# A change to a kernel

A Trainium2 kernel in raw Bass. Each change is traced through the code before it is run; then its result is given, and at the end why.

## The inputs

From the reference program:

~~~python
kernel_name = 'mk_conv_preact_d2_conv_nhwc64_e7ce08'
_drawn_inputs = setup_inputs
def setup_inputs(seed: int = 0):
    np.random.seed(seed)
    _w = jnp.asarray
    def _rec_inputs():
        import jax
        import jax.numpy as jnp
        _gk = jax.random.key(seed)
        x = -0.000125 + 0.9999 * jax.random.normal(jax.random.fold_in(_gk, 1), (8, 256, 256, 64), jnp.float32)
        return x
    x = _rec_inputs()
    def _L0_conv_setup():
        import jax, jax.numpy as jnp
        import numpy as np
        MODES = 12
        IN_C = 64
        OUT_C = 64
        key = jax.random.key(seed)
        k1, k2, k3 = jax.random.split(key, 3)
        x = jax.random.normal(k1, (8, 256, 256, IN_C), dtype=jnp.float32)
        w_real = jax.random.normal(k2, (IN_C, OUT_C, MODES, MODES), dtype=jnp.float32) * 0.01
        w_imag = jax.random.normal(k3, (IN_C, OUT_C, MODES, MODES), dtype=jnp.float32) * 0.01
        return {'x': x, 'w_real': w_real, 'w_imag': w_imag}
    _L0_conv_all = _L0_conv_setup()
    _L0_conv_in = {k: v for k, v in _L0_conv_all.items() if k in ('w_real', 'w_imag', )}
    del _L0_conv_all
    def _L1_conv_setup():
        import jax, jax.numpy as jnp
        import numpy as np
        M0F, M0B, M1 = (16, 16, 17)
        key = jax.random.key(seed)
        k1, k2, k3 = jax.random.split(key, 3)
        X = jax.random.normal(k1, (16, 128, 128, 64), dtype=jnp.float32)
        kernel_re = jax.random.uniform(k2, (32, 17, 64, 64), dtype=jnp.float32)
        kernel_im = jax.random.uniform(k3, (32, 17, 64, 64), dtype=jnp.float32)
        return {'X': X, 'kernel_re': kernel_re, 'kernel_im': kernel_im}
    _L1_conv_all = _L1_conv_setup()
    _L1_conv_in = {k: v for k, v in _L1_conv_all.items() if k in ('kernel_re', 'kernel_im', )}
    del _L1_conv_all
    return {
        "x": x,
        "L0_conv_w_real": _L0_conv_in["w_real"],
        "L0_conv_w_imag": _L0_conv_in["w_imag"],
        "L1_conv_kernel_re": _L1_conv_in["kernel_re"],
        "L1_conv_kernel_im": _L1_conv_in["kernel_im"],
    }
def setup_inputs(seed=0):
    import zlib
    import numpy as np
    out = dict(_drawn_inputs(seed))
    spreads = {}
    factors = {'L0_conv_w_real': 4.281, 'L0_conv_w_imag': 4.268}
    for name, (base, spread) in spreads.items():
        noise = np.random.default_rng([zlib.crc32(name.encode()), seed]).standard_normal(out[name].shape)
        drawn = base * np.exp(spread * noise) if base else spread * noise
        out[name] = jnp.asarray(drawn.astype(out[name].dtype))
    for name, factor in factors.items():
        out[name] = (out[name] * factor).astype(out[name].dtype)
    return out
~~~

## The kernel

This version passes the check below. Parts that the changes do not touch are left out, as marked.

~~~python
from contextlib import ExitStack
import numpy as np
import concourse.bass as bass
from concourse import mybir
F32 = mybir.dt.float32
F32R = mybir.dt.float32r
ALU = mybir.AluOpType
ACT = mybir.ActivationFunctionType
AX = mybir.AxisListType
B, H, W, C = 8, 256, 256, 64
P = 128
HT = H // P
WF, WH = 2, W // 2
M0 = 12
MR, NR = 17, 17
MX = 2 * (MR - 1)
MODES = MX * NR
NPIX = H * W
G = C // 2
EPS = 1e-5
SLOTS = 8
WS = WH // SLOTS
SLOT = HT * WF * WS * C
WT = 8
TILES = WH // WT
HB = 2 * MR
NE, NO = NR // 2 + 1, NR // 2
CG = 4
GROUPS = C // CG
BANK = 512
CHUNK = 16
CHUNKS = MODES // CHUNK
KG = CHUNK // 4
QG = 8
QGROUPS = -(-HB // QG)
PIECES = SLOTS // 2
PW = 2 * WS
ZG = BANK // (WF * PW)
ZGROUPS = C // ZG
FT = SLOTS * HT * WF * 2
PT = FT // PIECES
LOW = 64
SPLIT = LOW + HB
def columns(names_widths):
    at, out = 0, {}
    for name, width in names_widths:
        out[name] = (at, width)
        at += width
    return out, at
EARLY, EARLY_W = columns([("rows", HT * WF * 2 * HB), ("even", 2 * NE), ("odd", 2 * NO), ("turn", P), ("flip", P),
# ... lines 51 to 53 left out
STEPS = ["group_sums", "mean0", "meansq_x", "mean0_sq", "var0", "inv0", "dc0", "staged0", "staged0_dc", "y0_a", "y0_b",
         "seed_n0", "seed", "yh", "yh_dc", "cross", "cross_yh", "add_modes", "add_conj", "quad", "dquad", "mean1",
         "var1_part", "mean1_sq", "var1", "inv1", "inv1n", "dc1"]
AFTER = {name: i + 1 for i, name in enumerate(STEPS)}
LATE, LATE_W = columns([("ident", P)])
BACK, BACK_W = columns([("rows_high", HT * P), ("rows_low", HT * P), ("cols_high", W), ("cols_low", W)])
def rounded(a):
    bits = np.asarray(a, np.float32).view(np.uint32).astype(np.uint64)
    return ((bits + 0x7FF + ((bits >> 12) & 1)) & 0xFFFFF000).astype(np.uint32).view(np.float32).astype(np.float64)
def constants():
    early, late = np.zeros((P, EARLY_W)), np.zeros((P, LATE_W))
    def put(t, where, name, value, row=0):
        a, w = where[name]
        value = value.reshape(value.shape[0], -1)
        t[row:row + value.shape[0], a:a + value.shape[1]] = value
# ... lines 69 to 90 left out
    put(early, EARLY, "spread", np.tile(np.kron(np.eye(G), np.ones((1, 2))), (1, 2)) / (2 * NPIX))
# ... lines 92 to 101 left out
        high = rounded(value)
# ... lines 103 to 106 left out
def spectral_layers(nc, x, w_re, w_im, k_re, k_im, early_c, late_c, back_c, out):
    ctx = ExitStack()
    with ctx:
        def sem(name):
            return ctx.enter_context(nc.semaphore(name))
        place = [1152]
        def sb(name, width, dtype=F32, at=None):
            here = place[0] if at is None else at
            if at is None:
                place[0] += -(-width * 4 // 32) * 32
            return nc.alloc_sbuf_tensor_at(name, [P, width], dtype, offset=here)
        ring = sb("ring", SLOTS * SLOT)
        xm_at = place[0]
        xm = sb("xm", MODES * B)
        qs = sb("qs", C * HB, F32R, at=xm_at)
        arena_at = place[0]
        arena = sb("arena", MODES * 2 * B + 2 * WF * PW * C)
        z = sb("z", 2 * WF * PW * C, F32R, at=arena_at + MODES * 2 * B * 4)
        early = sb("early", EARLY_W)
        late = sb("late", LATE_W)
        back = sb("back", BACK_W, F32R)
        small = sb("small", 16 * B)
        banks = ctx.enter_context(nc.psum_tensor("banks", [P, 8, BANK], F32))
        def const(name, rows=P):
            t, where = (early, EARLY) if name in EARLY else (late, LATE)
            a, w = where[name]
            return t[0:rows, a:a + w]
        def split(name, a=0, w=None):
            at, width = BACK[name]
            return back[0:SPLIT, at + a:at + a + (w or width)]
        xs = ring[:, :].rearrange("p (s ht wf w c) -> p s ht wf w c", s=SLOTS, ht=HT, wf=WF, w=WS)
        xpos = ring[:, :].rearrange("p (hf pos g two) -> p hf g pos two", hf=2, g=G, two=2)
        xmv = xm[:, :].rearrange("p (m n b) -> p m n b", n=NR, b=B)
        def part(a, w, rows=P):
            return arena[0:rows, a:a + w], a + w
        rows_f, at = part(0, C * WH, 2 * HB)
        rows_t, at = part(at, 2 * HB * C)
        cols_f, at = part(at, 2 * MR * NR)
        bn, at = part(at, 2 * G * 6)
        sqa, at = part(at, 2 * G * 2)
        sqb, at = part(at, 2 * G * 2)
        sumsq, at = part(at, B * G)
# ... lines 149 to 159 left out
        xs0, at0x = part(at0, L0 * 2 * B)
        y0, at1 = part(at0x, L0 * 2 * B, C)
        yh, at1 = part(at1, L0 * B)
        tmp, at1 = part(at1, L0 * B)
        w0v = w0.rearrange("p (o f) -> p o f", f=L0)
        xs0v = xs0.rearrange("p (m n v b) -> p m n v b", m=M0, n=M0, v=2)
        xs0f = xs0.rearrange("p (f v b) -> p f v b", v=2, b=B)
        y0v = y0.rearrange("p (m n vb) -> p m n vb", m=M0, n=M0)
        y0f = y0.rearrange("p (f v b) -> p f v b", v=2, b=B)
        res, atr = part(0, MODES * 2 * B, C)
        assert atr <= at0
        raw, at2 = part(at0, 2 * CHUNK * C)
        assert at2 <= at0x
        raw2, at3 = part(at0x, 2 * CHUNK * C)
        kt, at3 = part(at3, 2 * CHUNK * C)
        assert at3 <= at1
        xst, at3 = part(at1, 2 * CHUNK * 2 * B)
        assert at3 <= arena.shape[1]
        rawv = raw.rearrange("p (k g ri e j) -> p k g ri e j", k=2, g=KG, ri=2, e=2)
        raw2v = raw2.rearrange("p (k g e rj) -> p k g e rj", k=2, g=KG, e=2)
        ktv = kt.rearrange("p (k f i) -> p k f i", k=2, f=CHUNK)
        xstv = xst.rearrange("p (k f v b) -> p k f v b", k=2, f=CHUNK, v=2)
        resv = res.rearrange("p (m n v b) -> p m n v b", n=NR, v=2, b=B)
        resf = res.rearrange("p (f vb) -> p f vb", vb=2 * B)
        tb = early[0:C, 0:HB * 2 * NR].rearrange("o (m r q n) -> o m r q n", m=MR, r=2, q=2)
        tbf = early[0:C, 0:HB * 2 * NR].rearrange("o (k nb) -> o k nb", k=HB)
        qsv = qs[:, :].rearrange("nb (o k) -> nb o k", k=HB)
        zv = z[:, :].rearrange("p (j wf w o) -> p j wf w o", j=2, wf=WF, w=PW)
        zg_view = z[:, :].rearrange("p (j x o) -> p j o x", j=2, o=C)
        def vec(i, rows=P):
            return small[0:rows, i * B:(i + 1) * B]
# ... lines 191 to 196 left out
        turned, turn_stored = sem("turned"), sem("turn_stored")
        cols_done, cols_stored = sem("cols_done"), sem("cols_stored")
        modes_done, modes_stored = sem("modes_done"), sem("modes_stored")
        stats_done, stat_step, sumsq_done = sem("stats_done"), sem("stat_step"), sem("sumsq_done")
        w0_loaded = sem("w0_loaded")
        pe_mix, act_mix, dve_mix = sem("pe_mix"), sem("act_mix"), sem("dve_mix")
        y0_done, y0_stored = sem("y0_done"), sem("y0_stored")
        res_cleared = sem("res_cleared")
        k_loaded = [sem(f"k_loaded{i}") for i in range(2)]
        regrouped_act, regrouped_dve = sem("regrouped_act"), sem("regrouped_dve")
        kt_done, kt_act, kt_dve = sem("kt_done"), sem("kt_act"), sem("kt_dve")
        staged, turned_done, turned_stored = sem("staged"), sem("turned_done"), sem("turned_stored")
        mixed, summed = sem("mixed"), sem("summed")
        split_ready, tb_cleared, tb_minus = sem("split_ready"), sem("tb_cleared"), sem("tb_minus")
        tb_ready, q_done, q_high, q_low = sem("tb_ready"), sem("q_done"), sem("q_high"), sem("q_low")
        z_done, z_high, z_low = sem("z_done"), sem("z_high"), sem("z_low")
        field_done, added = sem("field_done"), sem("added")
        stored = [sem(f"stored{s}") for s in range(SLOTS)]
        x_dram = x.rearrange("b (ht p) (wf s w) c -> b s ht p wf (w c)", p=P, wf=WF, s=SLOTS)
        out_dram = out.rearrange("b (ht p) (wf s w) c -> b s ht p wf (w c)", p=P, wf=WF, s=SLOTS)
        k_dram = [k.rearrange("x y i j -> (x y i j)").rearrange("(k g p ej) -> k p g ej", g=KG, p=P, ej=2 * C)
                  for k in (k_re, k_im)]
        block = ctx.enter_context(nc.Block())
        @block.sync
        def _(sp):
            sp.dma_start(early[:, :], early_c).then_inc(consts_loaded, 16)
            sp.dma_start(late[:, :], late_c).then_inc(consts_loaded, 16)
            sp.dma_start(back_raw, back_c).then_inc(back_loaded, 16)
            def load_x(b, s):
                for ht in range(HT):
                    src = x_dram[bass.ds(b, 1), s, ht].rearrange("b p wf n -> p (b wf) n")
                    sp.dma_start(xs[:, s, ht].rearrange("p wf w c -> p wf (w c)"), src).then_inc(x_loaded[s], 16)
            for s in range(SLOTS):
                load_x(0, s)
            with sp.Fori(1, B) as b:
                for s in range(SLOTS):
                    sp.wait_ge(rows_done, (b - 1) * TILES + 2 * s + 2)
                    if s % 4 == 0:
                        sp.wait_ge(stats_done, (b - 1) * TILES + 2 * s + 2)
                    load_x(b, s)
            sp.wait_ge(cols_done, B)
            sp.wait_ge(turned, B * GROUPS)
            sp.dma_start(w0v[0:C], w_re.rearrange("c o m n -> c o (m n)")).then_inc(w0_loaded, 16)
            sp.dma_start(w0v[C:P], w_im.rearrange("c o m n -> c o (m n)")).then_inc(w0_loaded, 16)
            def load_k(k, i):
                for ri in range(2):
                    src = k_dram[ri][k] if isinstance(k, int) else \
                        k_dram[ri][bass.ds(k, 1)].rearrange("k p g ej -> p (k g) ej")
                    sp.dma_start(rawv[:, i, :, ri].rearrange("p g e j -> p g (e j)"), src).then_inc(k_loaded[i], 16)
            sp.wait_ge(y0_done, 5)
            load_k(0, 0)
            load_k(1, 1)
            with sp.Fori(1, CHUNKS // 2) as kk:
                for i in range(2):
                    sp.wait_ge(regrouped_act, (kk - 1) * 2 + i + 1)
                    sp.wait_ge(regrouped_dve, (kk - 1) * 2 + i + 1)
                    load_k(2 * kk + i, i)
            def write_out(b, s, k):
                sp.wait_ge(added, k * FT + (s + 1) * (FT // SLOTS))
                for ht in range(HT):
                    dst = out_dram[bass.ds(b, 1), s, ht].rearrange("b p wf n -> p (b wf) n")
                    sp.dma_start(dst, xs[:, s, ht].rearrange("p wf w c -> p wf (w c)")).then_inc(stored[s], 16)
            def image(k, b, again):
                for s in range(SLOTS):
                    write_out(b, s, k)
                    if again and s >= 2:
                        sp.wait_ge(stored[s - 2], k * 32 + 32)
                        load_x(k, s - 2)
                if again:
                    for s in (SLOTS - 2, SLOTS - 1):
                        sp.wait_ge(stored[s], k * 32 + 32)
                        load_x(k, s)
            image(0, B - 1, True)
# ... lines 270 to 272 left out
            for s in range(SLOTS):
                sp.wait_ge(stored[s], B * 32)
        @block.tensor
        def _(pe):
            row_basis = const("rows").rearrange("p (ht wf k) -> p ht wf k", ht=HT, wf=WF)
            def row_product(b, t, i):
                ht, wf = i // WF, i % WF
                if i == 0:
                    pe.wait_ge(x_loaded[t // 2], b * 32 + 32)
                    if not (isinstance(b, int) and b == 0 and t < 4):
                        pe.wait_ge(rows_stored, b * TILES + t - 3)
                last = nc.tensor.matmul(banks[0:2 * HB, t % 4], row_basis[:, ht, wf],
                                        xs[:, t // 2, ht, wf, (t % 2) * WT:(t % 2 + 1) * WT, :],
                                        start=(i == 0), stop=(i == HT * WF - 1))
                if i == HT * WF - 1:
                    last.then_inc(rows_done, 1)
            def turn_group(b, g, first):
                if g == 0:
# ... lines 291 to 297 left out
                for j in range(CG):
                    last = nc.tensor.transpose(banks[:, 4 + g % 2, j * 2 * HB:(j + 1) * 2 * HB],
                                               rows_f[:, g * CG + j, :], const("ident")[0:2 * HB, 0:2 * HB])
                last.then_inc(turned, 1)
            def column_mode(b, i, first):
                if i == 0:
                    pe.wait_ge(turn_stored, b * GROUPS + GROUPS)
                    if not first:
                        pe.wait_ge(cols_stored, b * 2)
                odd, m = i // MR, i % MR
                name, width = (("even", 2 * NE), ("odd", 2 * NO))[odd]
                last = nc.tensor.matmul(banks[:, 6 + odd, m * width:(m + 1) * width],
                                        rows_t[:, i * 2 * C:(i + 1) * 2 * C], const(name), start=True, stop=True)
                if i == 2 * MR - 1:
                    last.then_inc(cols_done, 1)
            def complex_modes(b):
                pe.wait_ge(cols_stored, b * 2 + 2)
                for minus, mats in ((0, ("ident", "turn")), (1, ("flip", "flipturn"))):
                    for q in range(2):
                        src = cols_fv[:, q, 16:0:-1, :] if minus else cols_fv[:, q, 0:16, :]
                        last = nc.tensor.matmul(banks[:, 4 + minus, 0:MODES // 2], const(mats[q]), src,
                                                start=(q == 0), stop=(q == 1))
                    last.then_inc(modes_done, 1)
            pe.wait_ge(consts_loaded, 32)
            for t in range(TILES):
# ... lines 323 to 349 left out
            for b in range(B):
                last = nc.tensor.matmul(banks[0:G, 6, b:b + 1], sumsqv[:, b, :], const("ones"), start=True, stop=True)
            last.then_inc(pe_mix, 1)
            pe.wait_ge(modes_stored, 2 * B)
            nc.tensor.matmul(banks[:, 7, 0:B], const("pair_top"), xm[:, 0:B], start=True, stop=True)
# ... lines 355 to 359 left out
                nc.tensor.matmul(banks[:, t, 0:48 * B], const("minus_j"), xs0f[:, t * 48:(t + 1) * 48, 0, :],
                                 start=True, stop=True).then_inc(pe_mix, 1)
            pe.wait_ge(w0_loaded, 32)
            for f in range(L0):
                if f % 48 == 0:
                    pe.wait_ge(act_mix, 2 + f // 48)
                last = nc.tensor.matmul(banks[0:C, 3 + f // 32, (f % 32) * 2 * B:(f % 32 + 1) * 2 * B],
                                        w0v[:, :, f], xs0f[:, f], start=True, stop=True)
                if f % 32 == 31 or f == L0 - 1:
                    last.then_inc(y0_done, 1)
            pe.wait_ge(y0_stored, 3)
            pe.wait_ge(dve_mix, AFTER["y0_b"])
            for t in range(3):
                for v, name in enumerate(("place_re", "place_im")):
                    nc.tensor.matmul(banks[:, t, 0:48 * B], const(name, C), y0f[:, t * 48:(t + 1) * 48, v, :],
                                     start=(v == 0), stop=(v == 1))
            for v, name in enumerate(("place_re", "place_conj")):
                last = nc.tensor.matmul(banks[:, 3, 0:(M0 - 1) * B], const(name, C),
                                        y0v[:, M0 - 1:0:-1, 0, v * B:(v + 1) * B], start=(v == 0), stop=(v == 1))
            last.then_inc(pe_mix, 1)
            pe.wait_ge(dve_mix, AFTER["dquad"])
            nc.tensor.matmul(banks[:, 4, 0:B], const("pair_top"), xm[:, 0:B], start=True, stop=True)
            nc.tensor.matmul(banks[:, 4, B:2 * B], const("pair"), dquad, start=True, stop=True).then_inc(pe_mix, 1)
            def prepare(k, i, reused):
                pe.wait_ge(regrouped_act, k + 1)
                pe.wait_ge(regrouped_dve, k + 1)
                if reused:
                    pe.wait_ge(kt_act, k - 1)
                    pe.wait_ge(kt_dve, k - 1)
                for e in range(2):
                    for g in range(KG):
                        last = nc.tensor.transpose(banks[:, 2 * i + e, g * P:(g + 1) * P], raw2v[:, i, g, e, :],
                                                   const("ident"))
                    last.then_inc(kt_done, 1)
                pe.wait_ge(staged, k + 1)
                if reused:
                    pe.wait_ge(turned_stored, k - 1)
                nc.tensor.matmul(banks[:, 4 + i, 0:CHUNK * B], const("minus_j"), xstv[:, i, :, 0, :],
                                 start=True, stop=True).then_inc(turned_done, 1)
            def mix(k, i, reused):
                pe.wait_ge(kt_act, k + 1)
                pe.wait_ge(kt_dve, k + 1)
                pe.wait_ge(turned_stored, k + 1)
                if reused:
                    pe.wait_ge(summed, k - 1)
                for f in range(CHUNK):
                    last = nc.tensor.matmul(banks[0:C, 6 + i, f * 2 * B:(f + 1) * 2 * B], ktv[:, i, f], xstv[:, i, f],
                                            start=True, stop=True)
                last.then_inc(mixed, 1)
            prepare(0, 0, False)
            prepare(1, 1, False)
            mix(0, 0, False)
            prepare(2, 0, True)
            mix(1, 1, False)
            with pe.Fori(1, CHUNKS // 2 - 1) as kk:
                prepare(2 * kk + 1, 1, True)
                mix(2 * kk, 0, True)
                prepare(2 * kk + 2, 0, True)
                mix(2 * kk + 1, 1, True)
            prepare(CHUNKS - 1, 1, True)
            mix(CHUNKS - 2, 0, True)
            mix(CHUNKS - 1, 1, True)
            def inverse(k, first):
                pe.wait_ge(tb_ready, k + 1)
                for j in range(QGROUPS):
                    if not (first and j < 2):
                        pe.wait_ge(q_low, k * QGROUPS + j - 1)
                    a = j * QG * 2 * NR
                    last = nc.tensor.matmul(banks[:, j % 2, 0:C], early[0:C, a:a + P], const("ident")[0:C, 0:C],
                                            start=True, stop=True)
                    for c in range(1, min(QG, HB - j * QG)):
                        last = nc.tensor.transpose(banks[0:2 * NR, j % 2, c * C:(c + 1) * C], tbf[:, j * QG + c, :],
                                                   const("ident")[0:C, 0:C])
                    last.then_inc(q_done, 1)
                pe.wait_ge(q_low, k * QGROUPS + QGROUPS)
                if first:
                    pe.wait_ge(pads_cleared, 2)
                    pe.wait_ge(split_ready, 1)
                def columns_piece(j):
                    for zg in range(ZGROUPS):
                        n = j * ZGROUPS + zg
                        if not (first and n < 2):
                            pe.wait_ge(z_low, k * PIECES * ZGROUPS + n - 1)
                        for c in range(ZG):
                            for part in ("high", "low"):
                                where = split("cols_" + part).rearrange("nb (wf w) -> nb wf w", wf=WF)
                                last = nc.tensor.matmul(banks[0:HB, 2 + zg % 2, c * WF * PW:(c + 1) * WF * PW],
                                                        qsv[0:SPLIT, zg * ZG + c, :], where[:, :, j * PW:(j + 1) * PW],
                                                        start=(part == "high"), stop=(part == "low"))
                        last.then_inc(z_done, 1)
                def rows_piece(j):
                    pe.wait_ge(z_low, k * PIECES * ZGROUPS + (j + 1) * ZGROUPS)
                    for t in range(j * PT, (j + 1) * PT):
                        s, ht, wf, wh = t // 8, t // 4 % 2, t // 2 % 2, t % 2
                        if not (first and t < 4):
                            pe.wait_ge(added, k * FT + t - 3)
                        w_at = s % 2 * WS + wh * WT
                        for part in ("high", "low"):
                            last = nc.tensor.matmul(banks[:, 4 + t % 4, :], split("rows_" + part, ht * P, P),
                                                    zv[0:SPLIT, j % 2, wf, w_at:w_at + WT, :],
                                                    start=(part == "high"), stop=(part == "low"))
                        last.then_inc(field_done, 1)
                columns_piece(0)
                for j in range(PIECES):
                    if j + 1 < PIECES:
                        columns_piece(j + 1)
                    rows_piece(j)
# ... lines 467 to 470 left out
        def _(act):
            def store_rows(b, t, reused):
                act.wait_ge(rows_done, b * TILES + t + 1)
                if reused and t == 0:
                    act.wait_ge(turned, b * GROUPS)
                nc.scalar.copy(rows_f[:, :, t * WT:(t + 1) * WT].rearrange("k c w -> k w c"),
                               banks[0:2 * HB, t % 4, :].rearrange("k (w c) -> k w c", c=C)).then_inc(rows_stored, 1)
            def store_turned(b, g, reused):
                act.wait_ge(turned, b * GROUPS + g + 1)
                if reused and g == 0:
                    act.wait_ge(cols_done, b)
                nc.scalar.copy(rows_tv[:, :, g * CG:(g + 1) * CG].rearrange("w k c -> w c k"),
                               banks[:, 4 + g % 2, 0:CG * 2 * HB].rearrange("w (c k) -> w c k", c=CG)
                               ).then_inc(turn_stored, 1)
            def store_columns(b, reused):
                act.wait_ge(cols_done, b + 1)
                if reused:
                    act.wait_ge(modes_done, 2 * b)
                for odd, n in ((0, NE), (1, NO)):
                    nc.scalar.copy(cols_fv[:, :, :, odd::2].rearrange("p q m n -> p m q n"),
                                   banks[:, 6 + odd, 0:MR * 2 * n].rearrange("p (m q n) -> p m q n", m=MR, q=2)
                                   ).then_inc(cols_stored, 1)
            def store_modes(b):
                act.wait_ge(modes_done, 2 * b + 2)
                for minus in range(2):
                    dst = xm[:, :].rearrange("p (f b) -> p f b", b=B)[:, minus * MODES // 2:(minus + 1) * MODES // 2,
                                                                     bass.ds(b, 1)]
                    nc.scalar.copy(dst, banks[:, 4 + minus, 0:MODES // 2].rearrange("p (f b) -> p f b", b=1)
                                   ).then_inc(modes_stored, 1)
            act.wait_ge(back_loaded, 16)
            nc.scalar.copy(back[:, :], back_raw).then_inc(split_ready, 1)
            for t in range(TILES):
                store_rows(0, t, False)
            def forward(b, first):
                for g in range(GROUPS):
                    store_turned(b - 1, g, not first)
                for t in range(11):
                    store_rows(b, t, True)
                store_columns(b - 1, not first)
                for t in range(11, 13):
                    store_rows(b, t, True)
                store_modes(b - 1)
                for t in range(13, TILES):
                    store_rows(b, t, True)
# ... lines 515 to 520 left out
            store_modes(B - 1)
            act.wait_ge(dve_mix, AFTER["var0"])
            nc.scalar.activation(std0, var0, ACT.Sqrt, bias=const("eps")).then_inc(act_mix, 1)
            for t in range(3):
                act.wait_ge(pe_mix, 3 + t)
                nc.scalar.copy(xs0f[:, t * 48:(t + 1) * 48, 1, :],
                               banks[:, t, 0:48 * B].rearrange("p (f b) -> p f b", b=B)).then_inc(act_mix, 1)
            for t, n in ((0, 32), (2, 32), (4, 16)):
                act.wait_ge(y0_done, t + 1)
                nc.scalar.copy(y0[:, t * BANK:t * BANK + n * 2 * B], banks[0:C, 3 + t, 0:n * 2 * B]
                               ).then_inc(y0_stored, 1)
            act.wait_ge(dve_mix, AFTER["var1"])
            nc.scalar.activation(std1, var1, ACT.Sqrt, bias=const("eps")).then_inc(act_mix, 1)
            def regroup(k, i, loads, reused):
                act.wait_ge(k_loaded[i], loads * 32)
                if reused:
                    act.wait_ge(kt_done, 2 * k - 2)
                nc.scalar.copy(raw2v[:, i, :, :, 0:C], rawv[:, i, :, 0]).then_inc(regrouped_act, 1)
            def prepare(k, i, reused):
                act.wait_ge(kt_done, 2 * k + 1)
                if reused:
                    act.wait_ge(mixed, k - 1)
                nc.scalar.copy(ktv[:, i, :, 0::2], banks[:, 2 * i, :].rearrange("p (f i) -> p f i", f=CHUNK)
                               ).then_inc(kt_act, 1)
                act.wait_ge(turned_done, k + 1)
                nc.scalar.copy(xstv[:, i, :, 1, :], banks[:, 4 + i, 0:CHUNK * B].rearrange("p (f b) -> p f b", b=B)
                               ).then_inc(turned_stored, 1)
            act.wait_ge(pe_mix, 6)
            act.wait_ge(dve_mix, AFTER["dquad"])
            regroup(0, 0, 1, False)
            regroup(1, 1, 1, False)
            prepare(0, 0, False)
            regroup(2, 0, 2, True)
            prepare(1, 1, False)
            with act.Fori(1, CHUNKS // 2 - 1) as kk:
                regroup(2 * kk + 1, 1, kk + 1, True)
                prepare(2 * kk, 0, True)
                regroup(2 * kk + 2, 0, kk + 2, True)
                prepare(2 * kk + 1, 1, True)
            regroup(CHUNKS - 1, 1, CHUNKS // 2, True)
            prepare(CHUNKS - 2, 0, True)
            prepare(CHUNKS - 1, 1, True)
            def inverse(k):
                for j in range(QGROUPS):
                    n = min(QG, HB - j * QG)
                    act.wait_ge(q_done, k * QGROUPS + j + 1)
                    nc.scalar.copy(qsv[0:2 * NR, :, j * QG:j * QG + n].rearrange("nb o k -> nb k o"),
                                   banks[0:2 * NR, j % 2, 0:n * C].rearrange("nb (k o) -> nb k o", o=C)
                                   ).then_inc(q_high, 1)
                for n in range(PIECES * ZGROUPS):
                    j, zg = n // ZGROUPS, n % ZGROUPS
                    act.wait_ge(z_done, k * PIECES * ZGROUPS + n + 1)
                    nc.scalar.copy(zg_view[0:HB, j % 2, zg * ZG:(zg + 1) * ZG, :],
                                   banks[0:HB, 2 + zg % 2, :].rearrange("p (o x) -> p o x", o=ZG)
                                   ).then_inc(z_high, 1)
            act.wait_ge(pads_cleared, 2)
            inverse(0)
            with act.Fori(1, B) as k:
                inverse(k)
        @block.gpsimd
        def _(pool):
            pool.wait_ge(y0_done, 5)
            nc.gpsimd.memset(res, 0.0).then_inc(res_cleared, 1)
            pool.wait_ge(staged, CHUNKS)
            nc.gpsimd.memset(qs[:, :].bitcast(F32), 0.0).then_inc(pads_cleared, 1)
            pool.wait_ge(summed, CHUNKS)
            nc.gpsimd.memset(z[:, :].bitcast(F32), 0.0).then_inc(pads_cleared, 1)
        @block.vector
        def _(dve):
            def statistics(b):
                for hf in range(2):
                    for s in range(4 * hf, 4 * hf + 4):
                        dve.wait_ge(x_loaded[s], b * 32 + 32)
                    for g in range(G):
                        last = nc.vector.bn_stats(bnv[:, hf, g, :], xpos[:, hf, g])
                    last.then_inc(stats_done, TILES // 2)
                dve.wait_ge(stats_done, b * TILES + TILES)
                nc.vector.tensor_tensor(sqa.rearrange("p (x y) -> p x y", y=2), bns[:, :, :, 1], bns[:, :, :, 1],
                                        ALU.mult).then_inc(stat_step, 1)
                dve.wait_ge(stat_step, 2 * b + 1)
                nc.vector.scalar_tensor_tensor(sqb.rearrange("p (x y) -> p x y", y=2),
                                               sqa.rearrange("p (x y) -> p x y", y=2), float(SLOTS // 2 * SLOT // C),
                                               bns[:, :, :, 2], ALU.mult, ALU.add).then_inc(stat_step, 1)
                dve.wait_ge(stat_step, 2 * b + 2)
                nc.vector.tensor_reduce(sumsqv[:, bass.ds(b, 1), :].rearrange("p b g -> p (b g)"),
                                        sqb.rearrange("p (hf g eo) -> p g hf eo", hf=2, g=G), AX.XY,
                                        ALU.add).then_inc(sumsq_done, 1)
            with dve.Fori(0, B) as b:
                statistics(b)
            done = [0]
            def step(name, ins):
                done[0] += 1
                assert AFTER[name] == done[0]
                ins.then_inc(dve_mix, 1)
            def after(name):
                dve.wait_ge(dve_mix, AFTER[name])
# ... lines 617 to 625 left out
            step("var0", v.tensor_tensor(var0, meansq_x, mean0_sq, ALU.subtract))
            dve.wait_ge(act_mix, 1)
            step("inv0", v.reciprocal(inv0, std0))
            dve.wait_ge(modes_stored, 2 * B)
# ... lines 630 to 670 left out
            step("var1", v.tensor_tensor(var1, inv1, mean1_sq, ALU.subtract))
            dve.wait_ge(act_mix, 5)
            step("inv1", v.reciprocal(inv1, std1))
            after("inv1")
            step("inv1n", v.tensor_scalar(inv1n, inv1, 1.0 / NPIX, None, ALU.mult))
            step("dc1", v.scalar_tensor_tensor(xm[:, 0:B], mean1, const("minus_n_top"), xm[:, 0:B], ALU.mult,
                                               ALU.add))
            after("dc1")
            xf = xm[:, :].rearrange("p (f b) -> p f b", b=B)
            def regroup(k, i, loads, reused):
                dve.wait_ge(k_loaded[i], loads * 32)
                if reused:
                    dve.wait_ge(kt_done, 2 * k - 2)
                v.tensor_copy(raw2v[:, i, :, :, C:2 * C], rawv[:, i, :, 1]).then_inc(regrouped_dve, 1)
            def prepare(k, i, reused):
                if reused:
                    dve.wait_ge(mixed, k - 1)
                v.tensor_tensor(xstv[:, i, :, 0, :], xf[:, bass.ds(k * CHUNK, CHUNK), :],
                                inv1n.rearrange("p (f b) -> p f b", f=1).broadcast_to([P, CHUNK, B]), ALU.mult
                                ).then_inc(staged, 1)
                dve.wait_ge(kt_done, 2 * k + 2)
                v.tensor_copy(ktv[:, i, :, 1::2], banks[:, 2 * i + 1, :].rearrange("p (f i) -> p f i", f=CHUNK)
                              ).then_inc(kt_dve, 1)
            def add_up(k, i):
                dve.wait_ge(mixed, k + 1)
                dst = resf[:, bass.ds(k * CHUNK, CHUNK), :]
                v.tensor_tensor(dst, dst, banks[0:C, 6 + i, 0:CHUNK * 2 * B].rearrange("p (f vb) -> p f vb", f=CHUNK),
                                ALU.add).then_inc(summed, 1)
            regroup(0, 0, 1, False)
            regroup(1, 1, 1, False)
            prepare(0, 0, False)
            regroup(2, 0, 2, True)
            prepare(1, 1, False)
            add_up(0, 0)
            regroup(3, 1, 2, True)
            prepare(2, 0, True)
            add_up(1, 1)
            with dve.Fori(1, CHUNKS // 2 - 1) as kk:
                regroup(2 * kk + 2, 0, kk + 2, True)
                prepare(2 * kk + 1, 1, True)
                add_up(2 * kk, 0)
                regroup(2 * kk + 3, 1, kk + 2, True)
                prepare(2 * kk + 2, 0, True)
                add_up(2 * kk + 1, 1)
            prepare(CHUNKS - 1, 1, True)
            add_up(CHUNKS - 2, 0)
            add_up(CHUNKS - 1, 1)
            dve.wait_ge(summed, CHUNKS)
            v.memset(tb[:, 0, 1], 0.0).then_inc(tb_cleared, 1)
            dve.wait_ge(tb_cleared, 1)
            def bases(k, b):
# ... lines 722 to 736 left out
            def low_columns(k):
                for j in range(QGROUPS):
                    n = min(QG, HB - j * QG)
                    dve.wait_ge(q_high, k * QGROUPS + j + 1)
                    part = qsv[:, :, j * QG:j * QG + n].rearrange("nb o k -> nb k o")
                    v.tensor_tensor(part[LOW:LOW + 2 * NR], banks[0:2 * NR, j % 2, 0:n * C].rearrange(
                        "nb (k o) -> nb k o", o=C), part[0:2 * NR].bitcast(F32), ALU.subtract).then_inc(q_low, 1)
            def image(k, more):
                def low_parts(j):
                    for zg in range(ZGROUPS):
                        dve.wait_ge(z_high, k * PIECES * ZGROUPS + j * ZGROUPS + zg + 1)
                        part = zg_view[:, j % 2, zg * ZG:(zg + 1) * ZG, :]
                        v.tensor_tensor(part[LOW:SPLIT], banks[0:HB, 2 + zg % 2, :].rearrange("p (o x) -> p o x", o=ZG),
                                        part[0:HB].bitcast(F32), ALU.subtract).then_inc(z_low, 1)
                low_columns(k)
                low_parts(0)
                for j in range(PIECES):
# ... lines 754 to 758 left out
                    for t in range(j * PT, (j + 1) * PT):
# ... lines 760 to 764 left out
                        v.tensor_tensor(dst, dst, banks[:, 4 + t % 4, :].rearrange("p (w c) -> p w c", c=C),
                                        ALU.add).then_inc(added, 1)
            bases(0, B - 1)
            image(0, True)
# ... lines 769 to 771 left out
_INS = ["x", "L0_conv_w_real", "L0_conv_w_imag", "L1_conv_kernel_re", "L1_conv_kernel_im"]
def kernel(**inputs):
# ... lines 774 to 781 left out
    args = [nc.dram_tensor(f"in_{n}", a.shape, _mybir.dt.from_np(a.dtype), kind="ExternalInput").ap()
            for n, a in arrays.items()]
    out = nc.dram_tensor("out_0", (B, H, W, C), _mybir.dt.float32, kind="ExternalOutput").ap()
# ... lines 785 to 788 left out
~~~

## The check

Each version is built for the chip and then run in the instruction-level simulator with its race detector on. The run must end, and the outputs must be finite and agree with the reference within bounds. A version can fail by a data race, a semaphore race, a deadlock, NaN or inf, wrong values, a read of memory that it has not written, or a refusal by the build. The simulator fills memory that was never written with NaN and refuses most reads of bytes that still belong to an earlier tile.

## Change 1, to the kernel above

~~~diff
--- before.py
+++ after.py
@@ -125,6 +125,7 @@
         early = sb("early", EARLY_W)
         late = sb("late", LATE_W)
         back = sb("back", BACK_W, F32R)
+        minus_j_r = sb("minus_j_r", P, F32R)
         small = sb("small", 16 * B)
         banks = ctx.enter_context(nc.psum_tensor("banks", [P, 8, BANK], F32))
         def const(name, rows=P):
@@ -170,15 +171,17 @@
         assert atr <= at0
         raw, at2 = part(at0, 2 * CHUNK * C)
         assert at2 <= at0x
-        raw2, at3 = part(at0x, 2 * CHUNK * C)
-        kt, at3 = part(at3, 2 * CHUNK * C)
-        assert at3 <= at1
-        xst, at3 = part(at1, 2 * CHUNK * 2 * B)
+        room = arena_at + at2 * 4
+        kt = [sb(f"kt_{piece}", 2 * CHUNK * C, F32R, at=room + i * 8 * CHUNK * C) for i, piece in enumerate(("high", "low"))]
+        xst = sb("xst", 2 * CHUNK * 4 * B, F32R, at=room + 16 * CHUNK * C)
+        exact, at3 = part(at2 + 4 * CHUNK * C + 8 * CHUNK * B, 2 * CHUNK * B)
         assert at3 <= arena.shape[1]
-        rawv = raw.rearrange("p (k g ri e j) -> p k g ri e j", k=2, g=KG, ri=2, e=2)
-        raw2v = raw2.rearrange("p (k g e rj) -> p k g e rj", k=2, g=KG, e=2)
-        ktv = kt.rearrange("p (k f i) -> p k f i", k=2, f=CHUNK)
-        xstv = xst.rearrange("p (k f v b) -> p k f v b", k=2, f=CHUNK, v=2)
+        rawv = raw.rearrange("p (k g e ri j) -> p k g e ri j", k=2, g=KG, e=2, ri=2)
+        rawt = raw.rearrange("p (k g e rj) -> p k g e rj", k=2, g=KG, e=2)
+        ktv = [t[:, :].rearrange("p (k f i) -> p k f i", k=2, f=CHUNK) for t in kt]
+        xstv = xst[:, :].rearrange("p (k f part v b) -> p k f part v b", k=2, f=CHUNK, part=2, v=2)
+        xstf = xst[:, :].rearrange("p (k f x) -> p k f x", k=2, f=CHUNK)
+        exactv = exact.rearrange("p (k f b) -> p k f b", k=2, f=CHUNK)
         resv = res.rearrange("p (m n v b) -> p m n v b", n=NR, v=2, b=B)
         resf = res.rearrange("p (f vb) -> p f vb", vb=2 * B)
         tb = early[0:C, 0:HB * 2 * NR].rearrange("o (m r q n) -> o m r q n", m=MR, r=2, q=2)
@@ -203,10 +206,9 @@
         y0_done, y0_stored = sem("y0_done"), sem("y0_stored")
         res_cleared = sem("res_cleared")
         k_loaded = [sem(f"k_loaded{i}") for i in range(2)]
-        regrouped_act, regrouped_dve = sem("regrouped_act"), sem("regrouped_dve")
-        kt_done, kt_act, kt_dve = sem("kt_done"), sem("kt_act"), sem("kt_dve")
+        kt_done, kt_high, kt_low, exact_ready = sem("kt_done"), sem("kt_high"), sem("kt_low"), sem("exact_ready")
         staged, turned_done, turned_stored = sem("staged"), sem("turned_done"), sem("turned_stored")
-        mixed, summed = sem("mixed"), sem("summed")
+        mixed, low_summed, summed = sem("mixed"), sem("low_summed"), sem("summed")
         split_ready, tb_cleared, tb_minus = sem("split_ready"), sem("tb_cleared"), sem("tb_minus")
         tb_ready, q_done, q_high, q_low = sem("tb_ready"), sem("q_done"), sem("q_high"), sem("q_low")
         z_done, z_high, z_low = sem("z_done"), sem("z_high"), sem("z_low")
@@ -214,7 +216,7 @@
         stored = [sem(f"stored{s}") for s in range(SLOTS)]
         x_dram = x.rearrange("b (ht p) (wf s w) c -> b s ht p wf (w c)", p=P, wf=WF, s=SLOTS)
         out_dram = out.rearrange("b (ht p) (wf s w) c -> b s ht p wf (w c)", p=P, wf=WF, s=SLOTS)
-        k_dram = [k.rearrange("x y i j -> (x y i j)").rearrange("(k g p ej) -> k p g ej", g=KG, p=P, ej=2 * C)
+        k_dram = [k.rearrange("x y i j -> (x y i j)").rearrange("(k g p e j) -> k p g e j", g=KG, p=P, e=2, j=C)
                   for k in (k_re, k_im)]
         block = ctx.enter_context(nc.Block())
         @block.sync
@@ -240,16 +242,15 @@
             sp.dma_start(w0v[C:P], w_im.rearrange("c o m n -> c o (m n)")).then_inc(w0_loaded, 16)
             def load_k(k, i):
                 for ri in range(2):
-                    src = k_dram[ri][k] if isinstance(k, int) else \
-                        k_dram[ri][bass.ds(k, 1)].rearrange("k p g ej -> p (k g) ej")
-                    sp.dma_start(rawv[:, i, :, ri].rearrange("p g e j -> p g (e j)"), src).then_inc(k_loaded[i], 16)
+                    for e in range(2):
+                        src = k_dram[ri][bass.ds(k, 1), :, :, e].rearrange("k p g j -> p (k g) j")
+                        sp.dma_start(rawv[:, i, :, e, ri], src).then_inc(k_loaded[i], 16)
             sp.wait_ge(y0_done, 5)
             load_k(0, 0)
             load_k(1, 1)
             with sp.Fori(1, CHUNKS // 2) as kk:
                 for i in range(2):
-                    sp.wait_ge(regrouped_act, (kk - 1) * 2 + i + 1)
-                    sp.wait_ge(regrouped_dve, (kk - 1) * 2 + i + 1)
+                    sp.wait_ge(kt_done, (kk - 1) * 4 + 2 * i + 2)
                     load_k(2 * kk + i, i)
             def write_out(b, s, k):
                 sp.wait_ge(added, k * FT + (s + 1) * (FT // SLOTS))
@@ -380,43 +381,41 @@
             pe.wait_ge(dve_mix, AFTER["dquad"])
             nc.tensor.matmul(banks[:, 4, 0:B], const("pair_top"), xm[:, 0:B], start=True, stop=True)
             nc.tensor.matmul(banks[:, 4, B:2 * B], const("pair"), dquad, start=True, stop=True).then_inc(pe_mix, 1)
-            def prepare(k, i, reused):
-                pe.wait_ge(regrouped_act, k + 1)
-                pe.wait_ge(regrouped_dve, k + 1)
+            def prepare(k, i, loads, reused):
+                pe.wait_ge(k_loaded[i], loads * 64)
                 if reused:
-                    pe.wait_ge(kt_act, k - 1)
-                    pe.wait_ge(kt_dve, k - 1)
+                    pe.wait_ge(kt_low, 2 * k - 2)
                 for e in range(2):
                     for g in range(KG):
-                        last = nc.tensor.transpose(banks[:, 2 * i + e, g * P:(g + 1) * P], raw2v[:, i, g, e, :],
+                        last = nc.tensor.transpose(banks[:, 2 * i + e, g * P:(g + 1) * P], rawt[:, i, g, e, :],
                                                    const("ident"))
                     last.then_inc(kt_done, 1)
                 pe.wait_ge(staged, k + 1)
                 if reused:
                     pe.wait_ge(turned_stored, k - 1)
-                nc.tensor.matmul(banks[:, 4 + i, 0:CHUNK * B], const("minus_j"), xstv[:, i, :, 0, :],
+                nc.tensor.matmul(banks[:, 4 + i, 0:2 * CHUNK * B], minus_j_r[:, :], xstv[:, i, :, :, 0, :],
                                  start=True, stop=True).then_inc(turned_done, 1)
             def mix(k, i, reused):
-                pe.wait_ge(kt_act, k + 1)
-                pe.wait_ge(kt_dve, k + 1)
+                pe.wait_ge(kt_low, 2 * k + 2)
                 pe.wait_ge(turned_stored, k + 1)
                 if reused:
                     pe.wait_ge(summed, k - 1)
                 for f in range(CHUNK):
-                    last = nc.tensor.matmul(banks[0:C, 6 + i, f * 2 * B:(f + 1) * 2 * B], ktv[:, i, f], xstv[:, i, f],
-                                            start=True, stop=True)
+                    for piece in range(2):
+                        last = nc.tensor.matmul(banks[0:C, 6 + i, f * 4 * B:(f + 1) * 4 * B], ktv[piece][:, i, f],
+                                                xstf[:, i, f], start=(piece == 0), stop=(piece == 1))
                 last.then_inc(mixed, 1)
-            prepare(0, 0, False)
-            prepare(1, 1, False)
+            prepare(0, 0, 1, False)
+            prepare(1, 1, 1, False)
             mix(0, 0, False)
-            prepare(2, 0, True)
+            prepare(2, 0, 2, True)
             mix(1, 1, False)
             with pe.Fori(1, CHUNKS // 2 - 1) as kk:
-                prepare(2 * kk + 1, 1, True)
+                prepare(2 * kk + 1, 1, kk + 1, True)
                 mix(2 * kk, 0, True)
-                prepare(2 * kk + 2, 0, True)
+                prepare(2 * kk + 2, 0, kk + 2, True)
                 mix(2 * kk + 1, 1, True)
-            prepare(CHUNKS - 1, 1, True)
+            prepare(CHUNKS - 1, 1, CHUNKS // 2, True)
             mix(CHUNKS - 2, 0, True)
             mix(CHUNKS - 1, 1, True)
             def inverse(k, first):
@@ -545,21 +544,25 @@
                 act.wait_ge(turned_done, k + 1)
                 nc.scalar.copy(xstv[:, i, :, 1, :], banks[:, 4 + i, 0:CHUNK * B].rearrange("p (f b) -> p f b", b=B)
                                ).then_inc(turned_stored, 1)
+            def prepare(k, i, reused):
+                if reused:
+                    act.wait_ge(mixed, k - 1)
+                for e in range(2):
+                    act.wait_ge(kt_done, 2 * k + e + 1)
+                    nc.scalar.copy(ktv[0][:, i, :, e::2], banks[:, 2 * i + e, :].rearrange("p (f i) -> p f i", f=CHUNK)
+                                   ).then_inc(kt_high, 1)
+                act.wait_ge(turned_done, k + 1)
+                nc.scalar.copy(xstv[:, i, :, :, 1, :],
+                               banks[:, 4 + i, 0:2 * CHUNK * B].rearrange("p (f part b) -> p f part b", part=2, b=B)
+                               ).then_inc(turned_stored, 1)
+            nc.scalar.copy(minus_j_r[:, :], const("minus_j"))
             act.wait_ge(pe_mix, 6)
             act.wait_ge(dve_mix, AFTER["dquad"])
-            regroup(0, 0, 1, False)
-            regroup(1, 1, 1, False)
             prepare(0, 0, False)
-            regroup(2, 0, 2, True)
             prepare(1, 1, False)
-            with act.Fori(1, CHUNKS // 2 - 1) as kk:
-                regroup(2 * kk + 1, 1, kk + 1, True)
+            with act.Fori(1, CHUNKS // 2) as kk:
                 prepare(2 * kk, 0, True)
-                regroup(2 * kk + 2, 0, kk + 2, True)
                 prepare(2 * kk + 1, 1, True)
-            regroup(CHUNKS - 1, 1, CHUNKS // 2, True)
-            prepare(CHUNKS - 2, 0, True)
-            prepare(CHUNKS - 1, 1, True)
             def inverse(k):
                 for j in range(QGROUPS):
                     n = min(QG, HB - j * QG)
@@ -677,39 +680,36 @@
                                                ALU.add))
             after("dc1")
             xf = xm[:, :].rearrange("p (f b) -> p f b", b=B)
-            def regroup(k, i, loads, reused):
-                dve.wait_ge(k_loaded[i], loads * 32)
-                if reused:
-                    dve.wait_ge(kt_done, 2 * k - 2)
-                v.tensor_copy(raw2v[:, i, :, :, C:2 * C], rawv[:, i, :, 1]).then_inc(regrouped_dve, 1)
             def prepare(k, i, reused):
                 if reused:
                     dve.wait_ge(mixed, k - 1)
-                v.tensor_tensor(xstv[:, i, :, 0, :], xf[:, bass.ds(k * CHUNK, CHUNK), :],
+                v.tensor_tensor(exactv[:, i], xf[:, bass.ds(k * CHUNK, CHUNK), :],
                                 inv1n.rearrange("p (f b) -> p f b", f=1).broadcast_to([P, CHUNK, B]), ALU.mult
+                                ).then_inc(exact_ready, 1)
+                dve.wait_ge(exact_ready, 2 * k + 1)
+                v.tensor_copy(xstv[:, i, :, 0, 0, :], exactv[:, i]).then_inc(exact_ready, 1)
+                dve.wait_ge(exact_ready, 2 * k + 2)
+                v.tensor_tensor(xstv[:, i, :, 1, 0, :], exactv[:, i], xstv[:, i, :, 0, 0, :].bitcast(F32), ALU.subtract
                                 ).then_inc(staged, 1)
-                dve.wait_ge(kt_done, 2 * k + 2)
-                v.tensor_copy(ktv[:, i, :, 1::2], banks[:, 2 * i + 1, :].rearrange("p (f i) -> p f i", f=CHUNK)
-                              ).then_inc(kt_dve, 1)
+                for e in range(2):
+                    dve.wait_ge(kt_high, 2 * k + e + 1)
+                    v.tensor_tensor(ktv[1][:, i, :, e::2], banks[:, 2 * i + e, :].rearrange("p (f i) -> p f i", f=CHUNK),
+                                    ktv[0][:, i, :, e::2].bitcast(F32), ALU.subtract).then_inc(kt_low, 1)
             def add_up(k, i):
                 dve.wait_ge(mixed, k + 1)
                 dst = resf[:, bass.ds(k * CHUNK, CHUNK), :]
-                v.tensor_tensor(dst, dst, banks[0:C, 6 + i, 0:CHUNK * 2 * B].rearrange("p (f vb) -> p f vb", f=CHUNK),
-                                ALU.add).then_inc(summed, 1)
-            regroup(0, 0, 1, False)
-            regroup(1, 1, 1, False)
+                got = banks[0:C, 6 + i, :].rearrange("p (f part vb) -> p f part vb", f=CHUNK, part=2)
+                v.tensor_tensor(dst, dst, got[:, :, 1], ALU.add).then_inc(low_summed, 1)
+                dve.wait_ge(low_summed, k + 1)
+                v.tensor_tensor(dst, dst, got[:, :, 0], ALU.add).then_inc(summed, 1)
             prepare(0, 0, False)
-            regroup(2, 0, 2, True)
             prepare(1, 1, False)
             add_up(0, 0)
-            regroup(3, 1, 2, True)
             prepare(2, 0, True)
             add_up(1, 1)
             with dve.Fori(1, CHUNKS // 2 - 1) as kk:
-                regroup(2 * kk + 2, 0, kk + 2, True)
                 prepare(2 * kk + 1, 1, True)
                 add_up(2 * kk, 0)
-                regroup(2 * kk + 3, 1, kk + 2, True)
                 prepare(2 * kk + 2, 0, True)
                 add_up(2 * kk + 1, 1)
             prepare(CHUNKS - 1, 1, True)
~~~

### Trace

1. Hunks in order.
 - Allocation: new `minus_j_r`, P words of F32R (512 bytes), before `small`.
 - Arena: `raw2` goes. `kt` becomes a high and a low F32R tensor, `xst` an F32R tensor with a `part` axis, `exact` a new F32 piece. `rawv` and `rawt` are re-laid out.
 - Semaphores: `regrouped_act`, `regrouped_dve`, `kt_act`, `kt_dve` go. `kt_high`, `kt_low`, `exact_ready`, `low_summed` come.
 - Sync: four DMAs per `load_k` (64 per load). The reload waits on `kt_done`.
 - Tensor: `prepare` transposes `rawt` and multiplies `minus_j_r` into banks 4 and 5. `mix` runs two pieces into banks 6 and 7.
 - Scalar: a second `prepare`, the copy into `minus_j_r`, no regroup calls.
 - Vector: `exact`, high, low, `kt_low`, and a two-step `add_up`.

2. SBUF total, in bytes. Start 1152; ring 32768 words = 131072; xm 17408; arena 8704 + 8192 = 16896 words = 67584; late 512; back 1024 words = 4096; small 512. The sum is 222336, plus `early` and the new 512. The partition has 229376 bytes, so `early` may use up to about 6,500 bytes. Its list is partly left out. Names in use give rows 272, even 18, odd 16, about ten blocks of 128 (turn, flip, flipturn, minus_j, pair, pair_top, three place blocks, spread) and a few single columns, near 1589 words, about 6368 bytes. That comes to about 229216, which fits narrowly. The full list is not printed, so this remains a small open risk.

3. Arena offsets, in words from `at0`: `raw` 0 to 2048, `kt` high to 4096, `kt` low to 6144, `xst` to 7168, `exact` to 7424. In bytes `room + 8 * CHUNK * C` is 8192, which is one `kt`; `room + 16 * CHUNK * C` is 16384, where `xst` begins. There is no overlap. The old end was 6912 + 1024 = 7936, so the bound holds.

4. Do the new pieces overwrite live data? They cover the tail of `xs0` (to 2304), `y0` (to 4608), `yh` (to 5760) and `tmp` (to 6912). ACT writes `kt` high only after `pe_mix` 6, `dquad` and `kt_done` 1, and PE issues those transposes after waiting on `dquad`, past its reads of `xs0` and `y0`. DVE writes `xst` after its own chain through `dc1`. The later `z` memset waits `summed >= CHUNKS`. These close on printed waits; the DVE steps in between are partly left out.

5. Load counts. Chunk 0 gives `k_loaded[0]` 64 and PE waits `1 * 64`. Reload at kk=1, i=0 waits `kt_done` 2, i=1 waits 4: both transposes of chunk 0, then of chunk 1. In the PE loop, chunk 2kk+1 is load kk+1 and chunk 2kk+2 is load kk+2. The last, chunk 33, is load 17 = `CHUNKS // 2`. A second load on one semaphore begins only after PE has consumed the first, so the fills do not mix.

6. Bank reuse. PE `prepare(2)` waits `kt_low` 2, the two low passes of chunk 0; each low pass follows its `kt_high`. `kt` itself is guarded by ACT's wait on `mixed`, k-1. ACT and DVE do not meet in a bank, because the DVE low pass for `e` waits for ACT's high pass of that `e`. Banks 4 and 5 hold 2*16*8 = 256 columns and are guarded by `turned_stored`. Banks 6 and 7 hold 16*32 = 512 columns, exactly one bank.

7. Does accumulation survive in one bank? For each `f`, piece 0 starts and piece 1 follows at once. The next `f` clears bits only after the earlier group has closed. The Trainium skill's PSUM page says a starting matmul clears bits and not data, so earlier columns stand.

8. Deadlock at the first trips. PE runs prepare 0, 1, mix 0, prepare 2, mix 1. DVE runs prepare 0, 1, add 0, prepare 2, add 1. ACT runs prepare 0, 1, 2, 3. DVE `prepare(0)` needs `kt_high` 2, which needs only PE's transposes. `staged` is incremented ahead of that. DVE `prepare(2)` needs `mixed` 1, which comes from mix 0. `exact_ready` is two per chunk, and its waits 2k+1 and 2k+2 match. In a middle trip, chunk 3's `staged` needs `mixed` 2 from mix 1, already issued. No cycle appears.

9. Arithmetic: (high + low kernel) times (high | low x) fills columns part 0 and part 1, and `add_up` adds both with a wait between. The first, old `prepare` and `regroup` on ACT name deleted semaphores but are never called. The new `rawv` places `ri` inside `e`, which is the joined row that `rawt` transposes. This matches the former `raw2v`.

10. Who orders `minus_j_r`? Its only writer is ACT: `nc.scalar.copy(minus_j_r[:, :], const("minus_j"))`, with no `then_inc`. Its first reader is PE in `prepare(0)`, after `pe.wait_ge(k_loaded[0], 64)` and `pe.wait_ge(staged, 1)`. Could `staged` carry the order? DVE reaches it after `dve.wait_ge(act_mix, 5)`, but that increment sits on the `std1` activation, which stands before the copy on ACT. DVE then runs `inv1`, `inv1n`, `dc1` and the three staging steps without another ACT increment.

11. Could `kt_high` carry it? ACT increments it after the copy, but DVE waits for `kt_high` 1 only after the instruction that increments `staged`. PE waits on neither `kt_high` nor `kt_low` before the `minus_j_r` matmul of chunk 0; those waits come in `mix(0)`. PE's earlier waits are `y0_stored` 3 and `dquad`, both earlier still. The skill's overview page says engines run in parallel and synchronize only through semaphores. So the write and the first read are unordered.

12. For chunk 1, `staged` 2 comes after DVE has waited `kt_high` 2, signalled by ACT instructions later than the copy. Only the first matmul is exposed.

13. Weighing. The missing edge for `minus_j_r` is in the program on every schedule, even if the copy normally finishes far ahead of the matmul. The tight SBUF sum is only possible as a fault, and partly unseen. The forecast is a data race between ACT's write of `minus_j_r` and PE's first read of it.

Verdict before the run: it fails with a data race (chance of passing: 6 in 100).

### Result

The version failed with a data race.

~~~text
RaceCondition: Single-core race (core 0)
READ(minus_j_r_57) without proper synchronization with prior op WRITE(minus_j_r_57) which is Activation instruction #298, but this READ is only synchronized with Activation instructions through #297.
Prior Instruction I-3883 : ACT TensorCopy out=[dt.float32r@minus_j_r_57_set:[[128, 128], [1, 128]]] in=[dt.float32@early_54_set+690:[[1590, 128], [1, 128]]] 
Current Instruction I-1472 :  PE Matmult wait:S[staged]>=1 out=[dt.float32@banks_set+2048:[[4096, 128], [1, 256]]] in=[dt.float32r@xst_61_set:[[1024, 128], [16, 32], [1, 8]], dt.float32r@minus_j_r_57_set:[[128, 128], [1, 128]]] start_tensor_calc=True stop_tensor_calc=True tile_size=(128, 128) tile_position=(0, 0)  update:S[turned_done]++1
~~~

## Trying a fix

Steps 10 and 11 found this. In the message, Activation instruction #298 is the copy into `minus_j_r`, and the reader is the PE matmul waiting for `staged` 1, synchronized only through #297. A repair must signal that copy to PE before `prepare(0, 0, 1, False)`.

~~~diff
--- before.py
+++ after.py
@@ -206,4 +206,5 @@
         y0_done, y0_stored = sem("y0_done"), sem("y0_stored")
         res_cleared = sem("res_cleared")
+        minus_j_ready = sem("minus_j_ready")
         k_loaded = [sem(f"k_loaded{i}") for i in range(2)]
         kt_done, kt_high, kt_low, exact_ready = sem("kt_done"), sem("kt_high"), sem("kt_low"), sem("exact_ready")
@@ -406,4 +407,5 @@
                                                 xstf[:, i, f], start=(piece == 0), stop=(piece == 1))
                 last.then_inc(mixed, 1)
+            pe.wait_ge(minus_j_ready, 1)
             prepare(0, 0, 1, False)
             prepare(1, 1, 1, False)
@@ -556,5 +558,5 @@
                                banks[:, 4 + i, 0:2 * CHUNK * B].rearrange("p (f part b) -> p f part b", part=2, b=B)
                                ).then_inc(turned_stored, 1)
-            nc.scalar.copy(minus_j_r[:, :], const("minus_j"))
+            nc.scalar.copy(minus_j_r[:, :], const("minus_j")).then_inc(minus_j_ready, 1)
             act.wait_ge(pe_mix, 6)
             act.wait_ge(dve_mix, AFTER["dquad"])
~~~

The increment completes with the copy, and PE waits for it once before any read of `minus_j_r`. No cycle appears: the copy follows `std1`, whose PE inputs end with the `pe_mix` increment issued before the new wait. It adds one semaphore and no SBUF. The printed chunk counts and bank reuse close. What remains is a fault the race hid, in the two-piece arithmetic or behind left-out lines, which looks less likely than a pass. Chance of passing: 88 in 100.

The patched version passed the check.

The run confirms that the edge from ACT's copy to PE cures the race, and the check found no second fault behind it; a chip was not tried. The whole change is kept. The wait before `prepare(0, 0, 1, False)` also holds back chunk 0's transposes, which do not read `minus_j_r`; a wait just before the matmul would leave them free, so the sentence that a repair must signal the copy before that call asked for too much. That `std1`'s PE inputs end at the `pe_mix` increment rests on left-out DVE lines.

## Why change 1 failed

The deciding rule is the one in the Trainium skill's overview: engines run in parallel and meet only through semaphores. Before the change the matmul read `const("minus_j")` itself, which `pe.wait_ge(consts_loaded, 32)` covered. After `std1` the copy waits on nothing of its own, while the read lies behind a chain of DVE steps, so a chip would usually read the right data, though nothing guarantees it (not run).

The trace in hindsight. The forecast was right, and steps 10 and 11 decided it. One detail of step 11 is false without consequence: of the two semaphores `mix(0)` waits on `kt_low` only, and PE never waits on `kt_high`. Step 12 agrees with the code: `staged` 2 follows DVE's wait on `kt_high` 2.

Step 3 is false in "The old end was 6912 + 1024 = 7936". The old `xst` held `2 * CHUNK * 2 * B` = 512 words, so it ended at 7424, which is also the new end.

Step 2 rested on a left-out list and estimated `early` at "near 1589 words"; the message shows a row of 1590, which pads to the same 6368 bytes. The build accepted the space, and the patched version keeps the same allocation. Step 4 leaned in part on unprinted DVE steps; the pass reports no fault there.

To carry over. When a change adds a write by one engine that another engine will read, here a copy of a constant, check that some semaphore increment attached to a compute instruction or a drain of the writing engine, at or after that write, is waited for before the first read, by the reader itself or through a chain of waits and increments on other engines. An increment by the instruction just before the write does not cover it.
